# A change to a kernel

A Trainium2 kernel in Tile for eight cores. Each change is traced through the code before it is run; then its result is given, and at the end why.

## The inputs

From the reference program:

~~~python
kernel_name = 'mk_metaformer_d1_conv_nchw256_r4_a75ec5'
_drawn_inputs = setup_float32
def setup_float32(seed: int=0):
    np.random.seed(seed)
    _w = jnp.asarray
    def _rec_inputs():
        import jax
        import jax.numpy as jnp
        _gk = jax.random.key(0)
        x = 7.22e-05 + 1 * jax.random.normal(jax.random.fold_in(_gk, 1), (8, 64, 16, 16), jnp.float32)
        return x
    x = _rec_inputs()
    def _L0_conv_setup():
        import jax, jax.numpy as jnp
        import numpy as np
        key = jax.random.key(0)
        ks = jax.random.split(key, 7)
        B, C, H, W = (8, 64, 16, 16)
        Ck, Cv, Co = (32, 32, 64)
        s = lambda fan_in: 1.0 / np.sqrt(fan_in)
        return {'x': jax.random.normal(ks[0], (B, C, H, W), dtype=jnp.float32), 'w_kq': jax.random.normal(ks[1], (Ck, C), dtype=jnp.float32) * s(C), 'b_kq': jax.random.normal(ks[2], (Ck,), dtype=jnp.float32) * s(C), 'w_v': jax.random.normal(ks[3], (Cv, C), dtype=jnp.float32) * s(C), 'b_v': jax.random.normal(ks[4], (Cv,), dtype=jnp.float32) * s(C), 'w_o': jax.random.normal(ks[5], (Co, Cv), dtype=jnp.float32) * s(Cv), 'b_o': jax.random.normal(ks[6], (Co,), dtype=jnp.float32) * s(Cv)}
    _L0_conv_all = _L0_conv_setup()
    _L0_conv_in = {k: v for k, v in _L0_conv_all.items() if k in ('w_kq', 'b_kq', 'w_v', 'b_v', 'w_o', 'b_o')}
    del _L0_conv_all
    def _L0_ffn_setup():
        import jax, jax.numpy as jnp
        import numpy as np
        N_EXPERTS = 8
        TOP_K = 2
        key = jax.random.key(0)
        ks = jax.random.split(key, 5)
        B, T, C, E, H = (8, 512, 64, 8, 682)
        scale = 1.0 / np.sqrt(C)
        return {'x': jax.random.normal(ks[0], (B, T, C), dtype=jnp.float32), 'router_w': jax.random.normal(ks[1], (E, C), dtype=jnp.float32) * scale, 'w1': jax.random.normal(ks[2], (E, H, C), dtype=jnp.float32) * scale, 'w2': jax.random.normal(ks[3], (E, C, H), dtype=jnp.float32) * (1.0 / np.sqrt(H)), 'w3': jax.random.normal(ks[4], (E, H, C), dtype=jnp.float32) * scale}
    _L0_ffn_all = _L0_ffn_setup()
    _L0_ffn_in = {k: v for k, v in _L0_ffn_all.items() if k in ('router_w', 'w1', 'w2', 'w3')}
    del _L0_ffn_all
    return {'x': x, 'L0_conv_w_kq': _L0_conv_in['w_kq'], 'L0_conv_b_kq': _L0_conv_in['b_kq'], 'L0_conv_w_v': _L0_conv_in['w_v'], 'L0_conv_b_v': _L0_conv_in['b_v'], 'L0_conv_w_o': _L0_conv_in['w_o'], 'L0_conv_b_o': _L0_conv_in['b_o'], 'L0_ffn_router_w': _L0_ffn_in['router_w'], 'L0_ffn_w1': _L0_ffn_in['w1'], 'L0_ffn_w2': _L0_ffn_in['w2'], 'L0_ffn_w3': _L0_ffn_in['w3']}
def setup_float32(seed=0):
    import zlib
    import numpy as np
    out = dict(_drawn_inputs(seed))
    spreads = {}
    factors = {'L0_conv_b_kq': 4.796}
    for name, (base, spread) in spreads.items():
        noise = np.random.default_rng([zlib.crc32(name.encode()), seed]).standard_normal(out[name].shape)
        drawn = base * np.exp(spread * noise) if base else spread * noise
        out[name] = jnp.asarray(drawn.astype(out[name].dtype))
    for name, factor in factors.items():
        out[name] = (out[name] * factor).astype(out[name].dtype)
    return out
def setup_inputs():
    return {k: jnp.asarray(v).astype(jnp.bfloat16) for k, v in setup_float32(0).items()}
~~~

## The kernel

This version passes the check below.

~~~python
from concourse import mybir
F32 = mybir.dt.float32
BF = mybir.dt.bfloat16
ACT = mybir.ActivationFunctionType
OP = mybir.AluOpType
AX = mybir.AxisListType
ENG = mybir.EngineType
NE = 8
NM = 5
MAIN = 640
REM = 42
BASE0 = 0
CORES = ("core_a", "core_b", "hbm")
def input_shard_spec():
    return {
        "x": (CORES, None, None, None),
        "L0_ffn_w1": (CORES, None, None),
        "L0_ffn_w2": (CORES, None, None),
        "L0_ffn_w3": (CORES, None, None),
    }
def kernel(tc, ins, outs):
    nc = tc.nc
    ins = {k: v[tuple(slice(None) for _ in v.shape)] for k, v in ins.items()}
    out = outs[0][:, :, :, :]
    with tc.sbuf_pool(name="sb", bufs=1) as sb:
        wall = [
            sb.tile([128, NE, 384], BF, name="w13a"),
            sb.tile([128, NE, 320], BF, name="w13b"),
            sb.tile([128, NE, 384], BF, name="w2all"),
        ]
        every = sb.tile([64, NE, 256], BF, name="every")
        with tc.collective(
            replica_groups=[list(range(8))], shared_outs=[w[:] for w in wall] + [every[:]], sems=4
        ) as cc:
            with tc.manual_schedule(engines={ENG.PE, ENG.Activation, ENG.DVE, ENG.SP, ENG.Pool}):
                _body(tc, nc, sb, ins, out, cc, wall, every)
CAP = 128
def _body(tc, nc, sb, ins, out, cc, wall, every):
    x = ins["x"].rearrange("b c h w -> (b c) (h w)")
    w1, w3, w2 = (ins["L0_ffn_" + k].rearrange("e r c -> (e r) c") for k in ("w1", "w3", "w2"))
    def bcast(k, dst, src):
        inc = cc.remote_dma_broadcast_einops(dst[:], src, remote_sem=cc.sems[k], repeat="R p f -> S p R f")
        cc.wait_inc(cc.sems[k], inc, acquire=[dst[:]])
    def T(shape, dtype, name):
        return sb.tile(shape, dtype, name=name)
    xs = T([64, 256], BF, "xs")
    wkq = T([32, 64], BF, "wkq")
    wv = T([32, 64], BF, "wv")
    wo = T([64, 32], BF, "wo")
    bkq = T([32, 1], BF, "bkq")
    bv = T([32, 1], BF, "bv")
    bo = T([1, 64], BF, "bo")
    rw = T([8, 64], BF, "rw")
    w13n = [T([128, NM * 64], BF, f"wn{s}") for s in range(2)]
    w13r = [T([64, 64], BF, f"wr{s}") for s in range(2)]
    n2 = T([64, 704], BF, "n2")
    ones2 = T([128, 256], BF, "ones2")
    nc.vector.memset(ones2[:], 1.0)
    for s in range(2):
        nc.vector.memset(w13r[s][:], 0.0)
    nc.vector.memset(n2[:, 682:704], 0.0)
    nc.sync.dma_start(out=xs[:], in_=x)
    nc.scalar.dma_start(out=wkq[:], in_=ins["L0_conv_w_kq"])
    for s, w in enumerate((w1, w3)):
        nc.sync.dma_start(out=w13n[s][:], in_=w[0:MAIN].rearrange("(p m) c -> p (m c)", p=128))
    for s, w in enumerate((w1, w3)):
        nc.sync.dma_start(out=w13r[s][0:REM, :], in_=w[MAIN:682])
    nc.sync.dma_start(out=n2[:, 0:682], in_=w2)
    nc.sync.dma_start(out=rw[:], in_=ins["L0_ffn_router_w"])
    nc.sync.dma_start(out=bo[:], in_=ins["L0_conv_b_o"].unsqueeze(0))
    ident = T([128, 128], BF, "ident")
    nc.gpsimd.affine_select(
        out=ident[:], in_=ones2[:, 0:128], pattern=[[-1, 128]], compare_op=OP.is_equal, fill=0.0, base=0, channel_multiplier=1
    )
    nc.gpsimd.dma_start(out=bkq[:], in_=ins["L0_conv_b_kq"].unsqueeze(1))
    nc.gpsimd.dma_start(out=wo[:], in_=ins["L0_conv_w_o"])
    nc.gpsimd.dma_start(out=wv[:], in_=ins["L0_conv_w_v"])
    nc.gpsimd.dma_start(out=bv[:], in_=ins["L0_conv_b_v"].unsqueeze(1))
    tri = T([128, 128], BF, "tri")
    nc.gpsimd.affine_select(
        out=tri[:], in_=ones2[:, 0:128], pattern=[[1, 128]], compare_op=OP.is_ge, fill=0.0, base=0, channel_multiplier=-1
    )
    slot = T([128, 2 * CAP], BF, "slot")
    nc.gpsimd.iota(slot[:], pattern=[[1, 2 * CAP]], base=1, channel_multiplier=0, allow_small_or_imprecise_dtypes=True)
    eye2 = T([128, 64], BF, "eye2")
    for h in range(2):
        nc.gpsimd.tensor_copy(eye2[64 * h : 64 * h + 64, :], ident[64 * h : 64 * h + 64, 64 * h : 64 * h + 64])
    w2r = T([128, NE, 64], BF, "w2r")
    nc.gpsimd.memset(w2r[:], 0.0)
    nc.scalar.preload_act_table_set("natural_log_exp_and_others")
    mean64 = T([64, 32], BF, "mean64")
    nc.vector.memset(mean64[:], 1.0 / 64)
    eps6 = T([128, 1], F32, "eps6")
    nc.vector.memset(eps6[:], 1e-6)
    eps5 = T([128, 1], F32, "eps5")
    nc.vector.memset(eps5[:], 1e-5)
    ones = T([1, 128], BF, "ones")
    nc.vector.memset(ones[:], 1.0)
    cen = T([64, 128], BF, "cen")
    for h in range(2):
        nc.vector.tensor_scalar(cen[:, 64 * h : 64 * h + 64], ident[0:64, 0:64], -1.0 / 64, None, op0=OP.add)
    wloc = [T([128, 384], BF, "l0"), T([128, 320], BF, "l1"), T([128, 384], BF, "l2")]
    with tc.psum_pool(name="ps1", bufs=1) as ps1:
        def pa(shape, dtype=F32):
            return ps1.tile(shape, dtype, name="pa", tag="a", bufs=7)
        p_warm = ps1.tile([128, 256], F32, name="p_warm", tag="w", bufs=1)
        def warm(n):
            for _ in range(n):
                nc.tensor.matmul(p_warm[:], lhsT=ident[:], rhs=ones2[:])
        p_xc = pa([64, 256])
        nc.tensor.matmul(p_xc[:], lhsT=cen[:, 0:64], rhs=xs[:])
        p_xc2 = pa([64, 256])
        nc.tensor.matmul(p_xc2[:], lhsT=cen[:, 0:64], rhs=xs[:])
        sq = T([64, 256], BF, "sq")
        nc.scalar.activation(sq[:], p_xc[:], ACT.Square)
        xc = T([64, 256], BF, "xc")
        nc.vector.tensor_copy(xc[:], p_xc2[:])
        p_w = pa([64, 32], BF)
        nc.tensor.transpose(p_w[:, 0:32], wkq[:], ident[0:32, 0:32])
        wkqT = T([64, 32], BF, "wkqT")
        nc.vector.tensor_copy(wkqT[:], p_w[:, 0:32])
        p_var = pa([32, 256])
        nc.tensor.matmul(p_var[:], lhsT=mean64[:], rhs=sq[:])
        p_kq = pa([32, 256])
        nc.tensor.matmul(p_kq[:], lhsT=wkqT[:], rhs=xc[:])
        p_vT = pa([128, 2])
        for i in range(2):
            nc.tensor.matmul(p_vT[:, i : i + 1], lhsT=sq[:, 128 * i : 128 * i + 128], rhs=mean64[:, 0:1])
        lr = T([32, 256], F32, "lr")
        nc.scalar.activation(lr[:], p_var[:], ACT.Ln, bias=eps6[0:32, :])
        r = T([32, 256], F32, "r")
        nc.scalar.activation(r[:], lr[:], ACT.Exp, scale=-0.5)
        lrT = T([128, 2], F32, "lrT")
        nc.scalar.activation(lrT[:], p_vT[:], ACT.Ln, bias=eps6[:])
        rT = T([128, 2], F32, "rT")
        nc.scalar.activation(rT[:], lrT[:], ACT.Exp, scale=-0.5)
        bkq32 = T([32, 1], F32, "bkq32")
        nc.vector.tensor_copy(bkq32[:], bkq[:])
        p_w13 = pa([128, 704], BF)
        for s in range(2):
            o = slice(64 * s, 64 * s + 64)
            for m in range(NM):
                nc.tensor.transpose(p_w13[o, 128 * m : 128 * m + 128], w13n[s][:, 64 * m : 64 * m + 64], ident[:])
        nc.scalar.copy(wloc[0][:], p_w13[:, 0:384])
        bcast(0, wall[0], wloc[0][:])
        p_sm = pa([128, 256], BF)
        nc.tensor.transpose(p_sm[0:32, 0:64], wo[:], ident[0:64, 0:64])
        for i in range(2):
            nc.tensor.transpose(p_sm[:, 128 + 64 * i : 192 + 64 * i], xs[:, 128 * i : 128 * i + 128], ident[0:64, 0:64])
        woT = T([32, 64], BF, "woT")
        nc.scalar.copy(woT[:], p_sm[0:32, 0:64])
        t0 = T([32, 256], BF, "t0")
        nc.vector.tensor_tensor(t0[:], p_kq[:], r[:], op=OP.mult)
        tb = T([32, 256], BF, "tb")
        nc.vector.tensor_scalar(tb[:], t0[:], bkq32[:], None, op0=OP.add)
        p_s = [pa([128, 256]) for _ in range(2)]
        for i in range(2):
            nc.tensor.matmul(p_s[i][:], lhsT=tb[:, 128 * i : 128 * i + 128], rhs=t0[:])
        p_v = pa([128, 136])
        nc.tensor.matmul(p_v[0:64, 0:64], lhsT=wv[:], rhs=woT[:])
        wvoT = T([64, 64], BF, "wvoT")
        nc.scalar.copy(wvoT[:], p_v[0:64, 0:64])
        nc.tensor.transpose(p_sm[0:64, 64:72], rw[:], ident[0:8, 0:8])
        bvb = T([32, 128], BF, "bvb")
        nc.vector.tensor_copy(bvb[:], bv[:].to_broadcast([32, 128]))
        nmx = T([128, 2], F32, "nmx")
        for i in range(2):
            nc.vector.tensor_reduce(nmx[:, i : i + 1], p_s[i][:], axis=AX.X, op=OP.max, negate=True)
        zz = T([128, 2], F32, "zz")
        rz = T([128, 2], F32, "rz")
        et = T([128, 2, 256], BF, "et")
        eT = T([128, 2, 256], BF, "eT")
        for i in range(2):
            nc.scalar.activation(
                et[:, i, :], p_s[i][:], ACT.Exp, bias=nmx[:, i : i + 1], accum_out=zz[:, i : i + 1]
            )
        rw0 = T([64, 8], BF, "rw0")
        nc.vector.tensor_copy(rw0[:], p_sm[0:64, 64:72])
        for s in range(2):
            o = slice(64 * s, 64 * s + 64)
            nc.tensor.transpose(p_w13[o, 640:704], w13r[s][:], ident[0:64, 0:64])
        nc.scalar.copy(wloc[1][:], p_w13[:, 384:704])
        bcast(1, wall[1], wloc[1][:])
        p_vv = pa([128, 2, 64])
        for i in range(2):
            nc.tensor.matmul(p_vv[:, i, :], lhsT=xc[:, 128 * i : 128 * i + 128], rhs=wvoT[:])
        nc.tensor.matmul(p_v[:, 64:128], lhsT=bvb[:], rhs=woT[:], start=True, stop=False)
        nc.tensor.matmul(p_v[:, 64:128], lhsT=ones[:], rhs=bo[:], start=False, stop=True)
        nc.tensor.matmul(p_v[:, 128:136], lhsT=cen[:], rhs=rw0[:])
        vT = T([128, 2, 64], BF, "vT")
        for i in range(2):
            nc.vector.tensor_scalar(vT[:, i, :], p_vv[:, i, :], rT[:, i : i + 1], None, op0=OP.mult)
        t32 = T([128, 2, 64], F32, "t32")
        p_eT = []
        for i in range(2):
            p = pa([128, 2, 128], BF)
            p_eT.append(p)
            for j in range(2):
                nc.tensor.transpose(p[:, j, :], et[:, i, 128 * j : 128 * j + 128], ident[:])
            nc.vector.tensor_copy(eT[:, i, :], p[:].rearrange("p a b -> p (a b)"))
            nc.vector.reciprocal(rz[:, i : i + 1], zz[:, i : i + 1])
        rwT = T([128, 2, 8], BF, "rwT")
        nc.vector.tensor_copy(rwT[:, 0, :], p_v[:, 128:136])
        bb = T([128, 64], F32, "bb")
        nc.vector.tensor_copy(bb[:], p_v[:, 64:128])
        xTb = T([128, 2, 64], F32, "xTb")
        nc.vector.tensor_tensor(
            xTb[:],
            p_sm[:, 128:256].rearrange("p (a c) -> p a c", a=2),
            bb[:].unsqueeze(1).to_broadcast([128, 2, 64]),
            op=OP.add,
        )
        nc.vector.tensor_tensor(rwT[:, 1, :], p_v[:, 128:136], rwT[:, 0, :], op=OP.subtract)
        p_o = []
        for i in range(2):
            p = pa([128, 64])
            p_o.append(p)
            for j in range(2):
                nc.tensor.matmul(
                    p[:], lhsT=eT[:, i, 128 * j : 128 * j + 128], rhs=vT[:, j, :], start=(j == 0), stop=(j == 1)
                )
        for i in range(2):
            nc.vector.scalar_tensor_tensor(
                t32[:, i, :], p_o[i][:], rz[:, i : i + 1], xTb[:, i, :], op0=OP.mult, op1=OP.add
            )
        p_w2 = pa([128, 384], BF)
        for m in range(NM):
            nc.tensor.transpose(p_w2[:, 64 * m : 64 * m + 64], n2[:, m:MAIN:NM], ident[0:64, 0:64])
        for h in range(2):
            nc.tensor.transpose(p_w2[64 * h : 64 * h + 64, 320:384], n2[:, MAIN:704], ident[0:64, 0:64])
        warm(5)
        td = T([128, 2, 2, 64], BF, "td")
        nc.scalar.copy(td[:, :, 0, :], t32[:])
        st = T([128, 2, 6], F32, "st")
        mv = T([128, 2, 2], F32, "mv")
        for i in range(2):
            nc.vector.bn_stats(st[:, i, :], t32[:, i, :])
        nc.vector.tensor_tensor(td[:, :, 1, :], t32[:], td[:, :, 0, :], op=OP.subtract)
        for i in range(2):
            nc.vector.bn_aggr(mv[:, i, :], st[:, i, :])
        p_t = pa([128, 2, 128], BF)
        for i in range(2):
            nc.tensor.transpose(p_t[:, i, :], td[:, i, :, :], ident[:])
        warm(2)
        lr2 = T([128, 2], F32, "lr2")
        nc.scalar.activation(lr2[:], mv[:, :, 1], ACT.Ln, bias=eps5[:])
        rs = T([128, 2], F32, "rs")
        nc.scalar.activation(rs[:], lr2[:], ACT.Exp, scale=-0.5)
        nc.scalar.copy(wloc[2][:], p_w2[:])
        bcast(2, wall[2], wloc[2][:])
        hlT = T([128, 256], BF, "hlT")
        nc.vector.tensor_copy(hlT[:], p_t[:].rearrange("p a b -> p (a b)"))
        p_l = pa([128, 2, 8])
        for i in range(2):
            for j in range(2):
                nc.tensor.matmul(
                    p_l[:, i, :], lhsT=hlT[:, 128 * i : 128 * i + 128], rhs=rwT[:, j, :], start=(j == 0), stop=(j == 1)
                )
        warm(4)
        tn = T([128, 2, 2, 64], BF, "tn")
        for i in range(2):
            nc.vector.tensor_scalar(
                tn[:, i],
                t32[:, i, :].unsqueeze(1).to_broadcast([128, 2, 64]),
                mv[:, i, 0:1],
                rs[:, i : i + 1],
                op0=OP.subtract,
                op1=OP.mult,
            )
        top = T([128, 2, 8], F32, "top")
        for i in range(2):
            nc.vector.max(top[:, i, :], p_l[:, i, :])
        msk = T([128, 2, 8], BF, "msk")
        nc.vector.tensor_tensor(msk[:], p_l[:], top[:, :, 1:2].to_broadcast([128, 2, 8]), op=OP.is_ge)
        p_c = pa([128, 2, 8])
        nc.tensor.matmul(p_c[:, 0, :], lhsT=tri[:], rhs=msk[:, 0, :])
        nc.tensor.matmul(p_c[:, 1, :], lhsT=tri[:], rhs=msk[:, 1, :], start=True, stop=False)
        nc.tensor.matmul(p_c[:, 1, :], lhsT=ones2[:, 0:128], rhs=msk[:, 0, :], start=False, stop=True)
        p_n = pa([1, 8])
        for i in range(2):
            nc.tensor.matmul(p_n[:], lhsT=ones2[:, 0:1], rhs=msk[:, i, :], start=(i == 0), stop=(i == 1))
        warm(4)
        d = T([128, 2, 8], F32, "d")
        for i in range(2):
            nc.vector.tensor_scalar(
                d[:, i, :], p_l[:, i, :], top[:, i, 0:1], rs[:, i : i + 1], op0=OP.subtract, op1=OP.mult
            )
        ee = T([128, 2, 2, 8], F32, "ee")
        Z = T([128, 2], F32, "Z")
        for i in range(2):
            nc.scalar.activation(ee[:, 0, i, :], d[:, i, :], ACT.Exp, accum_out=Z[:, i : i + 1])
        nc.scalar.preload_act_table_set("silu_and_others")
        rank = T([128, 2, 8], F32, "rank")
        nc.vector.tensor_tensor(rank[:], p_c[:], msk[:], op=OP.mult)
        cnt = T([1, 1], mybir.dt.int32, "cnt")
        nc.vector.tensor_reduce(cnt[:], p_n[:], axis=AX.X, op=OP.max)
        class Pass:
            def __init__(self, name, base, tag):
                self.base = base
                self.P = T([128, 2, NE, CAP], BF, name + "P")
                self.PT = T([128, NE, 256], BF, name + "PT")
                self.X = T([128, NE, CAP], BF, name + "X")
                self.hs = T([128, 44, CAP], BF, name + "hs")
                self.hm = T([128, 44, CAP], BF, name + "hm")
                self.ys = T([128, NE, 64], BF, name + "ys")
                self.pye, self.tag = {}, tag
        one, two = Pass("a", BASE0, "y"), Pass("b", CAP - BASE0, "o")
        def onehot(z, eng, e):
            for i in range(2):
                eng.tensor_scalar(
                    z.P[:, i, e, :], slot[:, z.base : z.base + CAP], rank[:, i, e : e + 1], None, op0=OP.is_equal
                )
        for e in range(7):
            onehot(one, nc.vector, e)
        nc.gpsimd.tensor_tensor(ee[:, 1], ee[:, 0], msk[:], op=OP.mult)
        tr = T([128, 2, 6], F32, "tr")
        nc.gpsimd.tensor_scalar(Z[:], Z[:], 1e-9, None, op0=OP.mult)
        nc.gpsimd.tensor_tensor(tr[:, :, 0:4], ee[:, 1, :, 0:4], ee[:, 1, :, 4:8], op=OP.add)
        nc.gpsimd.tensor_tensor(tr[:, :, 4:6], tr[:, :, 0:2], tr[:, :, 2:4], op=OP.add)
        S = T([128, 2], F32, "S")
        nc.gpsimd.tensor_tensor(S[:], tr[:, :, 4], tr[:, :, 5], op=OP.add)
        nc.gpsimd.tensor_tensor(S[:], S[:], Z[:], op=OP.add)
        onehot(one, nc.gpsimd, 7)
        nc.vector.reciprocal(S[:], S[:])
        g = T([128, 2, 8], BF, "g")
        nc.gpsimd.tensor_tensor(g[:], ee[:, 1], S[:].unsqueeze(2).to_broadcast([128, 2, 8]), op=OP.mult)
        dg = T([128, 2, NE, 128], BF, "dg")
        for q in range(4):
            es = slice(2 * q, 2 * q + 2)
            nc.gpsimd.tensor_tensor(
                dg[:, :, es, :],
                ident[:].unsqueeze(1).unsqueeze(1).to_broadcast([128, 2, 2, 128]),
                g[:, :, es].unsqueeze(3).to_broadcast([128, 2, 2, 128]),
                op=OP.mult,
            )
            if q == 0:
                for h in range(2):
                    o = slice(64 * h, 64 * h + 64)
                    nc.gpsimd.tensor_copy(w2r[o, h::2, :], wall[2][o, h::2, 320:384])
    def wcol(e, m):
        return wall[0][:, e, 128 * m : 128 * m + 128] if m < 3 else wall[1][:, e, 128 * (m - 3) : 128 * m - 256]
    units = []
    for q in range(4):
        for e in (2 * q, 2 * q + 1):
            for m in range(NM):
                units.append([(e, wcol(e, m), slice(0, 128), wall[2][:, e, 64 * m : 64 * m + 64], m)])
        units.append(
            [(e, wall[1][:, e, 256:320], slice(64 * (e % 2), 64 * (e % 2) + 64), w2r[:, e, :], NM) for e in (2 * q, 2 * q + 1)]
        )
    NG = 11
    BUFS = {"h1": 2, "m": 3, "y": 2, "o": 1}
    yo = T([64, 256], BF, "yo")
    def experts(ps2, overflows):
        def gather(z, q, tag, copy):
            pX = ps2.tile([128, 2, CAP], F32, name="pX", tag=tag, bufs=BUFS[tag])
            for i in range(2):
                nc.tensor.matmul(
                    pX[:], lhsT=tn[:, i], rhs=z.P[:, i, 2 * q : 2 * q + 2, :], start=(i == 0), stop=(i == 1)
                )
            copy(z.X[:, 2 * q : 2 * q + 2, :], pX[:])
        def spread(z, q, copy):
            pT = ps2.tile([128, 2, 2, 128], F32, name="pT", tag="m", bufs=3)
            for e in range(2):
                for i in range(2):
                    nc.tensor.matmul(pT[:, e, i, :], lhsT=z.P[:, i, 2 * q + e, :], rhs=dg[:, i, 2 * q + e, :])
            copy(z.PT[:, 2 * q : 2 * q + 2, :], pT[:].rearrange("p a b c -> p a (b c)"))
        def hidden(z, k):
            p1 = ps2.tile([128, 4, CAP], F32, name="p1", tag="h1", bufs=2)
            p3 = ps2.tile([128, 4, CAP], F32, name="p3", tag="m", bufs=3)
            for a in range(4):
                for e, w, cols, w2s, m in units[4 * k + a]:
                    nc.tensor.matmul(p1[cols, a, :], lhsT=w[0:64], rhs=z.X[0:64, e, :])
                    nc.tensor.matmul(p3[cols, a, :], lhsT=w[64:128], rhs=z.X[64:128, e, :])
            n = 2 if k == NG - 1 else 4
            for a in range(0, 4, n):
                u = slice(4 * k + a, 4 * k + a + n)
                nc.scalar.activation(z.hs[:, u, :], p1[:, a : a + n, :], ACT.Silu)
                nc.vector.tensor_tensor(z.hm[:, u, :], p3[:, a : a + n, :], z.hs[:, u, :], op=OP.mult)
        def ymm(z, k):
            for u in range(4 * k, 4 * k + 4):
                q, j = divmod(u, 11)
                if j == 0:
                    z.pye[q] = ps2.tile([128, 2, 64], F32, name="p_ye", tag=z.tag, bufs=BUFS[z.tag])
                for e, w, cols, w2s, m in units[u]:
                    nc.tensor.matmul(
                        z.pye[q][:, e % 2, :], lhsT=z.hm[:, u, :], rhs=w2s,
                        start=(j == 0), stop=(m == NM and e % 2 == 1),
                    )
                if j == 10:
                    es = slice(2 * q, 2 * q + 2)
                    nc.vector.tensor_copy(z.ys[:, es, :], z.pye[q][:])
        def overflow():
            for e in range(NE):
                onehot(two, nc.vector, e)
            for q in range(4):
                gather(two, q, "m", nc.vector.tensor_copy)
                spread(two, q, nc.vector.tensor_copy)
            for k in range(NG):
                hidden(two, k)
                ymm(two, k)
            p_f = ps2.tile([128, 2, 64], F32, name="p_f", tag="h1", bufs=2)
            for i in range(2):
                for e in range(NE):
                    nc.tensor.matmul(
                        p_f[:, i, :], lhsT=two.PT[:, e, 128 * i : 128 * i + 128], rhs=two.ys[:, e, :],
                        start=(e == 0), stop=(e == NE - 1),
                    )
            nc.vector.tensor_tensor(t32[:], t32[:], p_f[:], op=OP.add)
            nc.vector.tensor_copy(td[:, :, 0, :], t32[:])
            nc.vector.tensor_tensor(td[:, :, 1, :], t32[:], td[:, :, 0, :], op=OP.subtract)
            p_t2 = ps2.tile([128, 256], BF, name="p_t2", tag="h1", bufs=2)
            for i in range(2):
                nc.tensor.transpose(p_t2[:, 128 * i : 128 * i + 128], td[:, i, :, :], ident[:])
            nc.vector.tensor_copy(hlT[:], p_t2[:])
        def main():
            p_y = [None]
            def combine(q):
                for e in (2 * q, 2 * q + 1):
                    nc.tensor.matmul(p_y[0][:], lhsT=one.ys[:, e, :], rhs=one.PT[:, e, :], start=False, stop=(e == NE - 1))
            def residual():
                p_y[0] = ps2.tile([64, 256], F32, name="p_y", tag="o", bufs=1)
                nc.tensor.matmul(p_y[0][:], lhsT=eye2[:], rhs=hlT[:], start=True, stop=False)
            for q in range(2):
                gather(one, q, "y", nc.scalar.copy)
            hidden(one, 0)
            gather(one, 2, "o", nc.scalar.copy)
            gather(one, 3, "y", nc.scalar.copy)
            for k in range(1, NG, 2):
                hidden(one, k)
                hidden(one, k + 1)
                if k == 1:
                    residual()
                if k == 5:
                    combine(0)
                if k == 9:
                    combine(1)
                for j in (k - 2, k - 1):
                    if j >= 0:
                        ymm(one, j)
                if k < 8:
                    spread(one, k // 2, nc.scalar.copy)
            ymm(one, NG - 2)
            combine(2)
            ymm(one, NG - 1)
            combine(3)
            nc.vector.tensor_copy(yo[:], p_y[0][:])
        if overflows:
            overflow()
        main()
    many = nc.values_load(
        cnt[0:1, 0:1], engines=[ENG.PE, ENG.Activation, ENG.DVE], min_val=0, max_val=256,
        skip_runtime_bounds_check_because="a count of 256 tokens",
    )
    with tc.If(many > CAP, preferred_fallthrough_block=False) as cmp:
        with tc.psum_pool(name="ps2", bufs=1, reuse_waits="tile") as ps2:
            experts(ps2, True)
    with cmp.Else():
        with tc.psum_pool(name="ps3", bufs=1, reuse_waits="tile") as ps3:
            experts(ps3, False)
    bcast(3, every, yo[:])
    o4 = out.rearrange("r c h w -> c r (h w)")
    for i, eng in enumerate((nc.sync, nc.scalar)):
        eng.dma_start(out=o4[32 * i : 32 * i + 32], in_=every[32 * i : 32 * i + 32, :, :])
~~~

## The check

Each version is built for the chip and then run in the instruction-level simulator with its race detector on. The run must end, and the outputs must be finite and agree with the reference within bounds. A version can fail by a data race, a semaphore race, a deadlock, NaN or inf, wrong values, a read of memory that it has not written, or a refusal by the build. The simulator fills memory that was never written with NaN and refuses most reads of bytes that still belong to an earlier tile. Tile gives a tile its slot at its first write; tiles of one tag take their slots in the order in which the code first writes them, while other ready work may be reordered; a deadlock over slots is found when the kernel is built.

## Change 1, to the kernel above

~~~diff
--- before.py
+++ after.py
@@ -303,7 +303,7 @@
                 self.hs = T([128, 44, CAP], BF, name + "hs")
                 self.hm = T([128, 44, CAP], BF, name + "hm")
                 self.ys = T([128, NE, 64], BF, name + "ys")
-                self.pye, self.tag = {}, tag
+                self.ph, self.pye, self.tag = {}, None, tag
         one, two = Pass("a", BASE0, "y"), Pass("b", CAP - BASE0, "o")
         def onehot(z, eng, e):
             for i in range(2):
@@ -341,14 +341,17 @@
         return wall[0][:, e, 128 * m : 128 * m + 128] if m < 3 else wall[1][:, e, 128 * (m - 3) : 128 * m - 256]
     units = []
     for q in range(4):
-        for e in (2 * q, 2 * q + 1):
-            for m in range(NM):
-                units.append([(e, wcol(e, m), slice(0, 128), wall[2][:, e, 64 * m : 64 * m + 64], m)])
-        units.append(
-            [(e, wall[1][:, e, 256:320], slice(64 * (e % 2), 64 * (e % 2) + 64), w2r[:, e, :], NM) for e in (2 * q, 2 * q + 1)]
-        )
+        rest = [
+            [(e, wall[1][:, e, 256:320], slice(64 * (e % 2), 64 * (e % 2) + 64), w2r[:, e, :]) for e in (2 * q, 2 * q + 1)]
+        ]
+        full = [
+            [(e, wcol(e, m), slice(0, 128), wall[2][:, e, 64 * m : 64 * m + 64])]
+            for e in (2 * q, 2 * q + 1)
+            for m in range(NM)
+        ]
+        units += full + rest if q < 3 else rest + full
     NG = 11
-    BUFS = {"h1": 2, "m": 3, "y": 2, "o": 1}
+    BUFS = {"h1": 3, "m": 3, "y": 1, "o": 1}
     yo = T([64, 256], BF, "yo")
     def experts(ps2, overflows):
         def gather(z, q, tag, copy):
@@ -365,30 +368,37 @@
                     nc.tensor.matmul(pT[:, e, i, :], lhsT=z.P[:, i, 2 * q + e, :], rhs=dg[:, i, 2 * q + e, :])
             copy(z.PT[:, 2 * q : 2 * q + 2, :], pT[:].rearrange("p a b c -> p a (b c)"))
         def hidden(z, k):
-            p1 = ps2.tile([128, 4, CAP], F32, name="p1", tag="h1", bufs=2)
+            p1 = ps2.tile([128, 4, CAP], F32, name="p1", tag="h1", bufs=3)
             p3 = ps2.tile([128, 4, CAP], F32, name="p3", tag="m", bufs=3)
+            z.ph[k] = p1, p3
             for a in range(4):
-                for e, w, cols, w2s, m in units[4 * k + a]:
+                for e, w, cols, w2s in units[4 * k + a]:
                     nc.tensor.matmul(p1[cols, a, :], lhsT=w[0:64], rhs=z.X[0:64, e, :])
                     nc.tensor.matmul(p3[cols, a, :], lhsT=w[64:128], rhs=z.X[64:128, e, :])
-            n = 2 if k == NG - 1 else 4
-            for a in range(0, 4, n):
-                u = slice(4 * k + a, 4 * k + a + n)
-                nc.scalar.activation(z.hs[:, u, :], p1[:, a : a + n, :], ACT.Silu)
-                nc.vector.tensor_tensor(z.hm[:, u, :], p3[:, a : a + n, :], z.hs[:, u, :], op=OP.mult)
-        def ymm(z, k):
-            for u in range(4 * k, 4 * k + 4):
-                q, j = divmod(u, 11)
-                if j == 0:
-                    z.pye[q] = ps2.tile([128, 2, 64], F32, name="p_ye", tag=z.tag, bufs=BUFS[z.tag])
-                for e, w, cols, w2s, m in units[u]:
+        def silu(z, k, a=0, n=4):
+            u = slice(4 * k + a, 4 * k + a + n)
+            nc.scalar.activation(z.hs[:, u, :], z.ph[k][0][:, a : a + n, :], ACT.Silu)
+        def mult(z, k, a=0, n=4):
+            u = slice(4 * k + a, 4 * k + a + n)
+            nc.vector.tensor_tensor(z.hm[:, u, :], z.ph[k][1][:, a : a + n, :], z.hs[:, u, :], op=OP.mult)
+        def ymm(z, k, a=0, n=4):
+            if z.pye is None:
+                z.pye = ps2.tile([128, NE, 64], F32, name="p_ye", tag=z.tag, bufs=1)
+            for u in range(4 * k + a, 4 * k + a + n):
+                j = u % 11
+                for e, w, cols, w2s in units[u]:
                     nc.tensor.matmul(
-                        z.pye[q][:, e % 2, :], lhsT=z.hm[:, u, :], rhs=w2s,
-                        start=(j == 0), stop=(m == NM and e % 2 == 1),
+                        z.pye[:, e, :], lhsT=z.hm[:, u, :], rhs=w2s,
+                        start=(j == 0 and e % 2 == 0), stop=(j == 10 and e % 2 == 1),
                     )
-                if j == 10:
-                    es = slice(2 * q, 2 * q + 2)
-                    nc.vector.tensor_copy(z.ys[:, es, :], z.pye[q][:])
+                if u == 38:
+                    evac(z, 6, 1)
+                elif u == 43:
+                    evac(z, 7, 1)
+                elif j == 10:
+                    evac(z, u // 11 * 2, 2)
+        def evac(z, e, n):
+            nc.vector.tensor_copy(z.ys[:, e : e + n, :], z.pye[:, e : e + n, :])
         def overflow():
             for e in range(NE):
                 onehot(two, nc.vector, e)
@@ -397,8 +407,10 @@
                 spread(two, q, nc.vector.tensor_copy)
             for k in range(NG):
                 hidden(two, k)
+                silu(two, k)
+                mult(two, k)
                 ymm(two, k)
-            p_f = ps2.tile([128, 2, 64], F32, name="p_f", tag="h1", bufs=2)
+            p_f = ps2.tile([128, 2, 64], F32, name="p_f", tag="h1", bufs=3)
             for i in range(2):
                 for e in range(NE):
                     nc.tensor.matmul(
@@ -408,41 +420,55 @@
             nc.vector.tensor_tensor(t32[:], t32[:], p_f[:], op=OP.add)
             nc.vector.tensor_copy(td[:, :, 0, :], t32[:])
             nc.vector.tensor_tensor(td[:, :, 1, :], t32[:], td[:, :, 0, :], op=OP.subtract)
-            p_t2 = ps2.tile([128, 256], BF, name="p_t2", tag="h1", bufs=2)
+            p_t2 = ps2.tile([128, 256], BF, name="p_t2", tag="h1", bufs=3)
             for i in range(2):
                 nc.tensor.transpose(p_t2[:, 128 * i : 128 * i + 128], td[:, i, :, :], ident[:])
             nc.vector.tensor_copy(hlT[:], p_t2[:])
         def main():
             p_y = [None]
-            def combine(q):
-                for e in (2 * q, 2 * q + 1):
+            def combine(*es):
+                for e in es:
                     nc.tensor.matmul(p_y[0][:], lhsT=one.ys[:, e, :], rhs=one.PT[:, e, :], start=False, stop=(e == NE - 1))
             def residual():
                 p_y[0] = ps2.tile([64, 256], F32, name="p_y", tag="o", bufs=1)
                 nc.tensor.matmul(p_y[0][:], lhsT=eye2[:], rhs=hlT[:], start=True, stop=False)
-            for q in range(2):
-                gather(one, q, "y", nc.scalar.copy)
-            hidden(one, 0)
-            gather(one, 2, "o", nc.scalar.copy)
-            gather(one, 3, "y", nc.scalar.copy)
-            for k in range(1, NG, 2):
+            def step(k):
                 hidden(one, k)
-                hidden(one, k + 1)
+                silu(one, k)
+                mult(one, k)
+            gather(one, 0, "y", nc.scalar.copy)
+            gather(one, 1, "o", nc.scalar.copy)
+            step(0)
+            gather(one, 2, "y", nc.scalar.copy)
+            gather(one, 3, "o", nc.scalar.copy)
+            for k in range(1, NG - 2, 2):
+                step(k)
+                step(k + 1)
                 if k == 1:
                     residual()
                 if k == 5:
-                    combine(0)
-                if k == 9:
-                    combine(1)
+                    combine(0, 1)
                 for j in (k - 2, k - 1):
                     if j >= 0:
                         ymm(one, j)
-                if k < 8:
-                    spread(one, k // 2, nc.scalar.copy)
-            ymm(one, NG - 2)
-            combine(2)
-            ymm(one, NG - 1)
-            combine(3)
+                spread(one, k // 2, nc.scalar.copy)
+            hidden(one, 9)
+            hidden(one, 10)
+            silu(one, 9)
+            mult(one, 9)
+            silu(one, 10, 0, 2)
+            silu(one, 10, 2, 2)
+            combine(2, 3)
+            ymm(one, 7)
+            ymm(one, 8)
+            mult(one, 10, 0, 2)
+            mult(one, 10, 2, 2)
+            combine(4, 5)
+            ymm(one, 9)
+            ymm(one, 10, 0, 2)
+            combine(6)
+            ymm(one, 10, 2, 2)
+            combine(7)
             nc.vector.tensor_copy(yo[:], p_y[0][:])
         if overflows:
             overflow()
~~~

### Trace

1. The diff, hunk by hunk.
 - `Pass`: `self.ph` is a new dict. `self.pye` changes from a dict to `None`.
 - `units`: pair 3 puts its remainder unit first, and the tuples lose `m`.
 - `BUFS`: h1 goes 2→3 and y goes 2→1.
 - `hidden`: split into `hidden`, `silu` and `mult`, with the tiles kept in `z.ph[k]`.
 - `ymm`: one `p_ye` `[128, NE, 64]` F32 is made under `if z.pye is None`. The start/stop flags change, and `evac` copies one or two experts.
 - `overflow`: calls `silu` and `mult`. `p_f` and `p_t2` take bufs=3.
 - `main`: gathers use tags y, o, y, o. The tail is unrolled with split steps.

2. Space. The tags h1 3 + m 3 + y 1 + o 1 make 8 banks, the whole of PSUM. `p_ye` holds 8·64·4 = 2048 bytes, exactly one bank. `p1`, `p3` and `pT` are each 2048 bytes, and each `pX` is 1024. No SBUF tile is added, so space closes.

3. Unit numbering. Pairs 0 to 2 have ten full units, then the remainder at j=10. Pair 3 has its remainder at u=33, expert 6 at 34..38, expert 7 at 39..43. `evac` runs at u=10, 21, 32 for pairs, at 38 for expert 6, and at 43 for expert 7. At u=43, j is also 10, but `elif u == 43` precedes that branch. Every expert is copied once, after its sixth contribution.

4. Does a start in the shared bank erase sums still open? The Trainium skill on PSUM says the first-matmul flag clears the written bits of the whole 2 KiB bank on the quadrants written, not the data.
 - Pair 0: u=0 starts on expert 0. Expert 1 first writes at u=5 with clear bits, so it overwrites.
 - Pair 1: the start at u=11 comes after pair 0's last sum at u=10. The data survives for `evac`.
 - Pair 3: u=33 starts on e=6. Then e=7 has start False and finds clear bits. Units 34 to 43 add.
 No open group is cut.

5. Can PE write expert 2 while DVE copies experts 0 and 1 from the same bank? Both go through one tile, and Tile serializes two engines on one bank within a tensor. Copying expert 6 before the stop at u=43 is a synchronised read of a partial bank, which the hardware allows. No conflict inside one tile.

6. Slots in one run of `main`.
 - Tag y: gather 0, gather 2, `p_ye`. Tag o: gather 1, gather 3, `p_y`.
 - The ACT copies of gathers 2 and 3 precede `residual` and `ymm(one, 0)`, so neither waits on later work.
 - Tag m: p3(0), p3(1), p3(2), pT(0), p3(3), and so on. pT(0) waits for `mult(one, 0)`. At the end p3(9) waits for p3(7) and p3(10) for p3(8); both mults are earlier on DVE.
 - Tag h1: p1(9) and p1(10) wait for silus 6 and 7.
 One run alone has no cycle.

7. Reads in the tail.
 - `range(1, 9, 2)` gives steps 1 to 8, `ymm` 0 to 6, and spreads 0 to 3.
 - `combine(0, 1)` at k=5 follows the copy at u=10 in `ymm(2)`, issued at k=3.
 - `combine(2, 3)` follows u=21, in `ymm(5)` at k=7.
 - `combine(4, 5)` follows u=32 in `ymm(8)`, `combine(6)` follows u=38 in `ymm(9)`, and `combine(7)` follows u=43.
 - `mult(one, 10, 0, 2)` writes hm 40..41 before `ymm(one, 10, 0, 2)` reads them.
 All written before read.

8. Is `z.pye` None whenever a run begins? `one` and `two` are built once in `_body`. But `experts` is traced twice: `experts(ps2, True)` under the If, and `experts(ps3, False)` under the Else. Python traces both bodies whatever the count turns out to be.
 - First trace: `ymm(one, 0)` finds None and sets `one.pye` to a tile of ps2.
 - Second trace: `one.pye` still holds that tile. The test fails, no tile is made in ps3, and all Else matmuls and `evac` reads name the tile of ps2, whose `with` has closed.
 The old line `z.pye[q] = ps2.tile(...)` at j == 0 replaced the tile on every trace. No printed line resets `pye`. By contrast `z.ph[k]` is overwritten by each `hidden`, so it is not stale.

9. What that tile does to the slots. ps2 and ps3 each take all 8 banks, so some ps3 slot needs the bank of the stale `p_ye`. A tile's release depends on all its accessors, and these now include the Else branch's `ymm` and `evac`, the last being `evac(z, 7, 1)`.
 - In the Else, before `ymm(one, 0)`, first writes have been issued for y (gathers 0 and 2), o (gathers 1 and 3, `residual`), h1 (p1(0) to p1(2)) and m (p3(0) to p3(2)). That is 1 + 1 + 3 + 3: all eight banks.
 - So whichever bank the stale tile occupies, an Else tile must take it before the stale tile's last access. That Else write waits for the release. The release waits for `evac` at u=43, which waits for matmuls behind the blocked write on PE, whose order is manual.
 The wait closes on itself.

10. What if the builder treats the closed pool differently? An assertion on a tile of a closed pool would be a refusal. Releasing at pool exit and accepting the access would let `p_ye` overwrite a live ps3 tile, giving stale reads, a race or wrong values. The printed lines do not show that check, but no reading leaves the Else branch sound.

11. Forecast: the arithmetic, flags and orders of a single run hold. The fault is `if z.pye is None` across two traces. It is present in every build, so it should be met before any simulated value. The most likely first sign is a slot cycle found at build, with outright refusal as the nearest alternative.

Verdict before the run: it deadlocks (chance of passing: 4 in 100).

### Result

The version deadlocked.

~~~text
concourse.bass_interp.DeadlockException: Deadlock detected!
Core 0, ins I-411, BassTileConditionalBlock from kernel.py::480 deadlocked waiting for instruction I-1174, InstMatmult from kernel.py::390 to complete in instruction I-411
Core 0, ins I-411, BassTileConditionalBlock from kernel.py::480 deadlocked waiting for instruction I-998, InstMatmult from kernel.py::390 to complete in instruction I-411
Core 0, ins I-411, BassTileConditionalBlock from /opt
~~~

## Trying a fix

Step 8 found this fault, and step 9 forecast a deadlock from it, by a path through the banks that the printed message does not show. In the message, line 480 is `with tc.If`, the block I-411, and line 390 is the `nc.tensor.matmul` of `ymm`, I-1174 and I-998. The cut third line is not needed. Making the tile at `k == 0` covers both passes.

~~~diff
--- before.py
+++ after.py
@@ -383,5 +383,5 @@
             nc.vector.tensor_tensor(z.hm[:, u, :], z.ph[k][1][:, a : a + n, :], z.hs[:, u, :], op=OP.mult)
         def ymm(z, k, a=0, n=4):
-            if z.pye is None:
+            if k == 0:
                 z.pye = ps2.tile([128, NE, 64], F32, name="p_ye", tag=z.tag, bufs=1)
             for u in range(4 * k + a, 4 * k + a + n):
~~~

Each run of a pass calls `ymm` with k of 0 exactly once and first, so each arm makes its own `p_ye` and no accessor crosses arms. Eight banks still suffice. The remaining risk is a second fault hidden so far: the copy of expert 6 before the last stop flag, or the split tail. The orders of steps 6 and 7 show neither a cycle nor an early read, so the risk is small. Chance of passing: 90 in 100.

The patched version stopped with an error in the simulator.

~~~text
concourse.bass_interp.WorkerFailure: Worker process crashed during simulation: 1 (exit code 1), 2 (exit code 1), 3 (exit code 1), 4 (exit code 1), 5 (exit code 1), 6 (exit code 1), 7 (exit code 1), 8 (exit code 1)
Worker 1 raised RuntimeError: Attempt to read from psum tensor p_ye_996 but that data is in the middle of an accumulation group.
(The other workers' errors are in this exception's `raised`, and on stderr.)
~~~

### A second try, on top of the first

The first fault is gone: the build closes, and the simulator now meets a second fault that it hid. Worker 1 refuses a read of `p_ye_996` inside an accumulation group. A pair opens its group on the even expert and closes it only at `j == 10` on the odd one. For pair 3 that is u=33 to u=43, yet `evac(z, 6, 1)` reads at u=38. Step 5 took this read as allowed; the check does not. The changed `units` order and the early copy set it off. Expert 6 needs a stop at u=38. Unit 33 also begins expert 7, whose sum would then straddle that stop. So expert 7's part of unit 33 moves to u=39 and opens its own group, making the two groups consecutive; `hm` of unit 33 is long written.

~~~diff
--- before.py
+++ after.py
@@ -387,8 +387,11 @@
             for u in range(4 * k + a, 4 * k + a + n):
                 j = u % 11
-                for e, w, cols, w2s in units[u]:
+                terms = [(u, *t) for t in units[u][: 1 if u == 33 else 2]]
+                if u == 39:
+                    terms.insert(0, (33, *units[33][1]))
+                for v, e, w, cols, w2s in terms:
                     nc.tensor.matmul(
-                        z.pye[:, e, :], lhsT=z.hm[:, u, :], rhs=w2s,
-                        start=(j == 0 and e % 2 == 0), stop=(j == 10 and e % 2 == 1),
+                        z.pye[:, e, :], lhsT=z.hm[:, v, :], rhs=w2s,
+                        start=(j == 0 and e % 2 == 0 or v < u), stop=(j == 10 and e % 2 == 1 or u == 38),
                     )
                 if u == 38:
~~~

Expert 6 now runs from u=33 to a stop at u=38 and is copied with no group open. Expert 7 then starts with its remainder, adds units 39 to 43 and stops. Its start clears only written bits, so expert 6's data stands, and Tile orders the write after the copy in the same bank. Each expert still gets six terms. The risk left is a later fault in the tail or in the wide arm that this stop hid. Chance of passing: 88 in 100.

The patched version passed the check.

The pass confirms both patches together, for the inputs of the check; the patched version was not run on a chip, and the result does not name the arm that ran. The second patch only satisfies the check: the copy of expert 6 now follows a stop flag, and the Trainium skill's page on PSUM gives that flag no observable effect on hardware. It gives up the early issue of expert 7's remainder matmul, now after that copy. The reset, the early copy and the split tail stay.

## Why change 1 failed

Tile's release rule decides the first fault: a tile is released only after all its accessors. Python traces both arms, so the second arm's matmuls and `evac` became accessors of the first arm's tile. The path through the eight banks is inferred from the code. In the kernel before the change, `z.pye[q] = ps2.tile(...)` at `j == 0` made a fresh tile in each trace.

The second fault was hidden by the first. The check's rule, as the message puts it, is that data of a PSUM tile may not be read while that data is in the middle of an accumulation group. The Trainium skill's page on PSUM allows a synchronised read of a partial sum, so this refusal is the check's and not the chip's. Before the change the copy ran only at `j == 10`, after the pair's stop, and each pair had its own tile.

On a chip. The build stops while the instructions are being ordered, so no program exists and nothing reaches a chip.

The trace in hindsight. The forecast of a deadlock was right, and for the right cause: step 8 decided it, by tracing `experts` in both arms and finding no reset of `pye`, and step 9 derived a cycle from the eight banks. Step 9's path through a blocking slot is not shown by the message, in which the block I-411 itself waits for matmuls of `ymm`. Step 10 left a refusal open; the result settles it as a deadlock. Step 11 added that the flags of a single run hold. The first try's run showed otherwise for the check: step 5 weighed the copy of expert 6 by the hardware's rule, and the simulator refuses that read. The patched version keeps the slot order of step 6 and the tail of step 7, and it passes.

To carry over. When a change caches a pool tile in an object that outlives the pool, count how often the code that fills it is traced, both arms of an If included, and check that the cache is reset for each pool. When a copy is moved earlier, look also whether the accumulation group it reads has had its stop: the check demands it, though the chip allows a synchronised read of a partial sum.
